# A change to a kernel

A Trainium2 kernel in raw Bass. Each change is traced through the code before it is run; then its result is given, and at the end why.

## The inputs

From the reference program:

~~~python
kernel_name = 'mk_conv_preact_d2_conv_nchw768_0a7936'
~~~

The reference program's inputs, by name, type and shape:

~~~text
x: float32 [16, 768, 32, 32]
L0_conv_W1: float32 [768, 768]
L0_conv_b1: float32 [768]
L0_conv_g1: float32 [768]
L0_conv_beta1: float32 [768]
L0_conv_W2: float32 [768, 768]
L0_conv_b2: float32 [768]
L0_conv_g2: float32 [768]
L0_conv_beta2: float32 [768]
L0_conv_W3: float32 [768, 768]
L0_conv_b3: float32 [768]
L1_conv_W: float32 [768, 768]
L1_conv_b: float32 [768]
~~~

## The kernel

This version passes the check below. Lines that stand in the diff are not repeated here, as marked.

~~~python
from contextlib import ExitStack
from typing import NamedTuple
import concourse.bass as bass
from concourse import mybir
F32 = mybir.dt.float32
F32R = mybir.dt.float32r
ALU = mybir.AluOpType
ACT = mybir.ActivationFunctionType
AX = mybir.AxisListType
P = 128
B, C, HW = 16, 768, 1024
T = C // P
CPG = C // 32
PPG = CPG // T
TOK = 256
TILES = HW // TOK
PAIRS = TILES // 2
LAYERS = 3
XCH = 512
XPIECES = range(T * HW // XCH)
RING = 3
EPS_LN = 1e-6
EPS_GN = 1e-5
PHASES = [(layer, 2 * pair + par, par) for pair in range(PAIRS) for layer in range(LAYERS) for par in range(2)]
NPH = len(PHASES)
# ... lines 26 to 36 stand in the diff
    slot: int
    use: object
    kind: str
def small_no(im, name):
    if im.kind == "first":
        return N_SETUP_SMALL + [u for u in SMALL if u not in PREV].index(name)
    base = N_SETUP_SMALL + len(SMALL) - len(PREV) + (im.i - 1) * len(SMALL)
    if im.kind == "end":
        return base - len(NEXT) + PREV.index(name)
    return base + (SMALL if im.kind == "mid" else [u for u in SMALL if u not in NEXT]).index(name)
def step_no(im, name):
    if im.kind == "setup":
        return ["x_mean", "x_spread"].index(name) + 1
    if im.kind == "first":
        return 2 + [s for s in STEPS if s not in PREV_STEPS].index(name) + 1
    base = 2 + len(STEPS) - len(PREV_STEPS) + (im.i - 1) * len(STEPS)
    if im.kind == "end":
        base = base - (len(STEPS) - len(PREV_STEPS))
    return base + STEPS.index(name) + 1
def program(nc, x, W1, b1, g1, beta1, W2, b2, g2, beta2, W3, b3, LW, Lb, out):
    x_v = x.rearrange("b (p t) h w -> b p t (h w)", p=P)
    out_v = out.rearrange("b (p t) h w -> b p t (h w)", p=P)
    ctx = ExitStack()
    with ctx:
        def sb(name, shape, dt=F32):
            return ctx.enter_context(nc.sbuf_tensor(name, shape, dt))
        def psum(name, shape):
            return ctx.enter_context(nc.psum_tensor(name, shape, F32))
        def sem(name):
            return ctx.enter_context(nc.semaphore(name))
        h = [psum(f"h{par}", [P, T, TOK]) for par in range(2)]
        small = psum("small", [P, 512])
        bc = psum("bc", [P, 512])
        w_hi = sb("w_hi", [P, LAYERS, T, T, P], F32R)
        w_lo = sb("w_lo", [P, LAYERS, T, T, P], F32R)
        lw = sb("lw", [P, T, T, P])
        x_sb = sb("x_sb", [P, 2, T, HW])
        a_hi = sb("a_hi", [P, 2, T, TOK], F32R)
        a_lo = sb("a_lo", [P, 2, T, TOK], F32R)
        t_ring = sb("t_ring", [P, RING, TOK])
        sq = sb("sq", [P, 2, TOK])
        sqsum = sb("sqsum", [P, TOK])
        diag = sb("diag", [P, TOK])
        ident = sb("ident", [P, P])
        ones = sb("ones", [P, P])
        gmean = sb("gmean", [P, P])
        vec = sb("vec", [P, 8, T])
        bias = [vec[:, 0, :], vec[:, 1, :], vec[:, 2, :]]
        gam = [vec[:, 3, :], vec[:, 4, :]]
        bet = [vec[:, 5, :], vec[:, 6, :]]
        lbias = vec[:, 7, :]
        xstat = sb("xstat", [P, T * HW // XCH, 6])
        ystat = sb("ystat", [P, T, TILES, 6])
        scal = sb("scal", [P, 58])
        ymean = scal[:, 0:12].rearrange("p (t a) -> p t a", t=T)
        gs = scal[:, 12:28].rearrange("p (w a) -> p w a", w=2)
        lnv = scal[:, 28:30]
# ... lines 94 to 99 stand in the diff
        x_loaded = [sem(f"x_loaded{s}") for s in range(2)]
        stored = [sem(f"stored{s}") for s in range(2)]
        const_ready = sem("const_ready")
        gm_ready = sem("gm_ready")
        wstep = sem("wstep")
        wt_ready = sem("wt_ready")
# ... lines 106 to 111 stand in the diff
        sq_used = sem("sq_used")
        small_ready = sem("small_ready")
        small_used = sem("small_used")
        rstd_ready = sem("rstd_ready")
        diag_ready = sem("diag_ready")
        bc_ready = sem("bc_ready")
        rb_ready = sem("rb_ready")
        t_ready = sem("t_ready")
        act_ready = sem("act_ready")
        hi_ready = sem("hi_ready")
        split_ready = sem("split_ready")
        x1_ready = sem("x1_ready")
        ystat_ready = sem("ystat_ready")
        xstat_ready = sem("xstat_ready")
        step = sem("step")
        grstd_ready = sem("grstd_ready")
        gx_ready = sem("gx_ready")
        xse_ready = sem("xse_ready")
        out_ready = sem("out_ready")
        def at(im, per_image, k):
            return im.i * per_image + k
        setup, end = Img(-1, 1, 0, "setup"), Img(B, 0, B // 2, "end")
        def wt_row(r):
            return h[r % 2][:, 0:C // TOK, :].rearrange("p a b -> p (a b)")
        def images(eng, first, mid, last):
            first(Img(0, 0, 0, "first"))
            with eng.Fori(0, (B - 2) // 2) as j:
                mid(Img(2 * j + 1, 1, j, "mid"))
                mid(Img(2 * j + 2, 0, j + 1, "mid"))
            last(Img(B - 1, 1, (B - 2) // 2, "last"))
        def after(im):
            return Img(im.i + 1, 1 - im.slot, im.use + im.slot, "")
        def before(im):
            return Img(im.i - 1, 1 - im.slot, im.use - 1 + im.slot, "")
# ... lines 146 to 167 stand in the diff
                for half in range(2):
                    sp.wait_ge(out_ready, at(im, T, 3 * half + 3))
                    sp.dma_start(out_v[im.i, :, 3 * half:3 * half + 3, :],
                                 x_sb[:, im.slot, 3 * half:3 * half + 3, :]).then_inc(stored[im.slot], 16)
            def image(im):
                prev = before(im)
                store(prev)
                if im.kind == "mid":
                    sp.wait_ge(stored[prev.slot], (prev.use + 1) * 32)
                    load_x(after(im))
            images(sp, lambda im: None, image, image)
            last = Img(B - 1, 1, (B - 2) // 2, "")
            store(last)
            sp.wait_ge(stored[0], B // 2 * 32)
            sp.wait_ge(stored[1], B // 2 * 32)
        @block.tensor
        def _(pe):
# ... lines 185 to 194 stand in the diff
                        pe.wait_ge(lw_ready, r - 1 - LAYERS * T)
# ... lines 196 to 214 stand in the diff
                for half in range(2):
                    mm = nc.tensor.matmul(small[:, half:half + 1], sqsum[:, half * P:(half + 1) * P], ones[:, 0:1],
                                          start=True, stop=True)
                mm.then_inc(small_ready, 1)
            def ln_broadcast(im, q):
# ... lines 220 to 249 stand in the diff
                if k - 2 in LN:
                    pe.wait_ge(t_ready, at(im, T * len(LN), T * LN.index(k - 2) + planes))
                elif k >= 2:
                    pe.wait_ge(x1_ready, at(im, T * TILES, T * PHASES[k - 2][1] + planes))
                elif im.kind != "first":
                    pe.wait_ge(x1_ready, at(im, T * TILES, T * (k - 2) + planes))
            def phase(im, k):
                layer, _, par = PHASES[k]
                for o in range(T):
                    if o % OPB == 0:
                        bank_free(im, k, o // OPB)
                    for c in range(T):
                        if o == 0:
                            pe.wait_ge(split_ready, at(im, NPH * T, k * T + c + 1))
                        hi, lo = a_hi[:, par, c, :], a_lo[:, par, c, :]
                        acc = h[par][:, o, :]
# ... lines 266 to 274 stand in the diff
            pe.wait_ge(lw_ready, T)
# ... lines 276 to 298 stand in the diff
                act.wait_ge(h_ready, at(im, NPH * BANKS, k * BANKS + o // OPB + 1))
                if o >= 2:
                    act.wait_ge(sq_used, at(im, 5 * len(LN), 5 * q + max(o - 2, 1)))
                elif not (im.kind == "first" and q == 0):
                    act.wait_ge(sq_used, at(im, 5 * len(LN), 5 * q - 1 + o))
                nc.scalar.activation(sq[:, o % 2, :], h[par][:, o, :], ACT.Square, bias=bias[layer][:, o:o + 1],
                                     scale=1.0).then_inc(sq_ready, 1)
            def spread(im, q):
                act.wait_ge(bc_ready, at(im, len(LN), q + 1))
                nc.scalar.activation(diag[:], bc[:, 0:TOK], ACT.Copy).then_inc(rb_ready, 1)
            def gelu(im, q, o):
                k = LN[q]
                layer = PHASES[k][0]
                act.wait_ge(t_ready, at(im, T * len(LN), T * q + o + 1))
# ... lines 313 to 324 stand in the diff
                if prev is not None:
                    square(im, prev, 4)
                    square(im, prev, 5)
                if k == 0:
                    prep(im, im, 1, 1, 0)
                    prep(im, im, 1, 1, 1)
                if k in (5, 6):
                    prep(im, im, k - 3, k + 1, 0)
                    prep(im, im, k - 3, k + 1, 1)
                if k == NPH - 1 and im.kind != "last":
                    prep(im, after(im), 0, NPH, 0)
                    prep(im, after(im), 0, NPH, 1)
                if this is not None:
                    square(im, this, 0)
                    square(im, this, 1)
                if prev is not None:
                    spread(im, prev)
                    for o in range(3):
                        gelu(im, prev, o)
                if this is not None:
                    square(im, this, 2)
                    square(im, this, 3)
                if prev is not None:
                    for o in range(3, T):
                        gelu(im, prev, o)
# ... lines 350 to 358 stand in the diff
            nc.gpsimd.memset(mhalf, -0.5).then_inc(const_ready, 1)
            nc.gpsimd.memset(ones[:], 1.0).then_inc(const_ready, 1)
            nc.gpsimd.memset(ident[:], 0.0).then_inc(const_ready, 1)
            nc.gpsimd.memset(gmean[:], 1.0 / PPG).then_inc(const_ready, 1)
            pool.wait_ge(const_ready, 4)
            nc.gpsimd.affine_select(out=ident[:], in_=ident[:], compare_op=ALU.not_equal, fill=1.0, base=0,
                                    pattern=[[-1, P]], channel_multiplier=1).then_inc(const_ready, 1)
            groups = gmean[:].rearrange("p (g r) -> p g r", r=PPG)
            nc.gpsimd.affine_select(out=groups, in_=groups, compare_op=ALU.is_ge, fill=0.0, base=0,
                                    pattern=[[-PPG, P // PPG], [0, PPG]], channel_multiplier=1).then_inc(gm_ready, 1)
            pool.wait_ge(gm_ready, 1)
            nc.gpsimd.affine_select(out=groups, in_=groups, compare_op=ALU.is_ge, fill=0.0, base=PPG - 1,
                                    pattern=[[PPG, P // PPG], [0, PPG]], channel_multiplier=-1).then_inc(const_ready, 1)
            def group_rstd(n, which):
                pool.wait_ge(small_used, n + 1)
                nc.gpsimd.tensor_tensor(gs[:, which, 6:7], gs[:, which, 5:6], mhalf[:, 0:1], ALU.pow) \
                    .then_inc(grstd_ready, 1)
            def add(im, q, n):
                value = at(im, T * len(LN), T * q + n + 2)
                pool.wait_ge(sq_ready, value)
                if n == 0:
                    if q > 0:
                        pool.wait_ge(small_used, small_no(im, f"ln{q - 1}") + 1)
                    elif im.kind != "first":
                        pool.wait_ge(small_used, small_no(im, "ln0") - len(NEXT))
                    nc.gpsimd.tensor_tensor(sqsum[:], sq[:, 0, :], sq[:, 1, :], ALU.add).then_inc(sq_used, 1)
                else:
                    pool.wait_ge(sq_used, at(im, 5 * len(LN), 5 * q + n))
                    nc.gpsimd.tensor_tensor(sqsum[:], sqsum[:], sq[:, (n + 1) % 2, :], ALU.add).then_inc(sq_used, 1)
            def ln_rstd(im, q):
                pool.wait_ge(small_used, small_no(im, f"ln{q}") + 1)
                nc.gpsimd.tensor_tensor(lnr, lnv, mhalf, ALU.pow).then_inc(rstd_ready, 1)
            def image(im):
                for k in range(NPH):
                    prev = LN.index(k - 1) if k - 1 in LN else None
                    this = LN.index(k) if k in LN else None
                    if prev is not None:
                        add(im, prev, 3)
                        add(im, prev, 4)
                        ln_rstd(im, prev)
                    if this is not None:
                        add(im, this, 0)
                    if k == 1 and im.kind != "first":
                        group_rstd(small_no(im, "g2"), 1)
                    if k == 10 and im.kind != "last":
                        group_rstd(small_no(im, "gx2"), 0)
                    if this is not None:
                        add(im, this, 1)
                        add(im, this, 2)
            group_rstd(3, 0)
            images(pool, image, image, image)
            group_rstd(small_no(end, "g2"), 1)
        @block.vector
        def _(dve):
# ... lines 413 to 441 stand in the diff
                nc.vector.bn_stats(xstat[:, n, :], x_sb[:, im.slot, t, piece * XCH:(piece + 1) * XCH]) \
                    .then_inc(xstat_ready, 1)
            def gn_mean(im, which, name):
                if which == 0:
                    dve.wait_ge(xstat_ready, (im.i + 2) * len(XPIECES))
                    dve.nop(nofuse=True)
                    stat = xstat[:].rearrange("p a b -> p (a b)")
                else:
                    dve.wait_ge(ystat_ready, im.i * T * TILES)
                    dve.nop(nofuse=True)
                    for t in range(T):
                        nc.vector.bn_aggr(ymean[:, t, :], ystat[:, t, :, :].rearrange("p a b -> p (a b)"))
                    stat = ystat[:].rearrange("p t a b -> p (t a b)")
                nc.vector.bn_aggr(gs[:, which, 0:2], stat).then_inc(step, 1)
            def gn_spread(im, which, n, name):
                mean, var, gmean_, dev, spread_ = (gs[:, which, c:c + 1] for c in range(5))
                dve.wait_ge(small_ready, n + 1)
                nc.vector.tensor_copy(gmean_, small[:, 0:1])
                nc.vector.tensor_tensor(dev, mean, small[:, 0:1], ALU.subtract).then_inc(small_used, 1)
                dve.wait_ge(small_used, n + 1)
                nc.vector.scalar_tensor_tensor(out=spread_, in0=dev, scalar=dev, in1=var, op0=ALU.mult,
                                               op1=ALU.add).then_inc(step, 1)
            def gn_var(im, which, n):
                dve.wait_ge(small_ready, n + 1)
                nc.vector.tensor_scalar(gs[:, which, 5:6], small[:, 0:1], EPS_GN, None, ALU.add) \
                    .then_inc(small_used, 1)
            def gn_shift(count):
                dve.wait_ge(grstd_ready, count)
                nc.vector.scalar_tensor_tensor(out=gs[:, 0, 7:8], in0=gs[:, 0, 2:3], scalar=-1.0, in1=gs[:, 0, 6:7],
                                               op0=ALU.mult, op1=ALU.mult).then_inc(gx_ready, 1)
            def squeeze_input(im):
# ... lines 473 to 484 stand in the diff
                dve.wait_ge(step, step_no(im, "gate"))
                nc.vector.tensor_scalar(z, z, gs[:, 1, 6:7], None, ALU.mult).then_inc(step, 1)
                dve.wait_ge(step, step_no(im, "gain"))
                nc.vector.tensor_scalar(gain, z, 1.0, None, ALU.add)
                nc.vector.tensor_scalar(shift, z, gs[:, 1, 2:3], -1.0, ALU.mult, ALU.mult).then_inc(step, 1)
                dve.wait_ge(step, step_no(im, "shift"))
            def excite(im, planes):
                for o in planes:
                    plane = x_sb[:, before(im).slot, o, :]
                    nc.vector.tensor_scalar(plane, plane, se[:, 2, o:o + 1], se[:, 3, o:o + 1], ALU.mult, ALU.add) \
                        .then_inc(out_ready, 1)
            def ln_var(im, q):
                dve.wait_ge(small_ready, small_no(im, f"ln{q}") + 1)
                nc.vector.tensor_scalar(lnv, small[:, 0:2], 1.0 / C, EPS_LN, ALU.mult, ALU.add) \
                    .then_inc(small_used, 1)
            def ln_diag(im, q):
                dve.wait_ge(rstd_ready, at(im, len(LN), q + 1))
                nc.vector.tensor_tensor(diag[:].rearrange("p (a b) -> p a b", a=2),
                                        ident[:].unsqueeze(1).to_broadcast([P, 2, P]),
                                        lnr.unsqueeze(2).to_broadcast([P, 2, P]), ALU.mult).then_inc(diag_ready, 1)
            def normalise(im, q, o):
                layer, _, par = PHASES[LN[q]]
                if o == 0:
                    dve.wait_ge(rb_ready, at(im, len(LN), q + 1))
                dve.wait_ge(split_ready, at(im, NPH * T, (LN[q] + 2) * T + o - RING + 1))
                nc.vector.scalar_tensor_tensor(out=t_ring[:, o % RING, :], in0=h[par][:, o, :],
                                               scalar=bias[layer][:, o:o + 1], in1=diag[:],
                                               op0=ALU.add, op1=ALU.mult).then_inc(t_ready, 1)
            def split(im, k, o, n, between=None):
                par = PHASES[k % NPH][2]
                src = t_ring[:, o % RING:o % RING + n, :]
                hi, lo = a_hi[:, par, o:o + n, :], a_lo[:, par, o:o + n, :]
                dve.wait_ge(act_ready, at(im, NPH * T, k * T + o + n))
                nc.vector.tensor_copy(hi, src).then_inc(hi_ready, n)
                if between:
                    between()
                dve.wait_ge(hi_ready, at(im, NPH * T, k * T + o + n))
                nc.vector.tensor_tensor(lo, src, hi.bitcast(F32), ALU.subtract).then_inc(split_ready, n)
            def x1(im, tile, o):
                k = [p[:2] for p in PHASES].index((LAYERS - 1, tile))
                xs = x_sb[:, im.slot, o, tile * TOK:(tile + 1) * TOK]
                if o == 0:
                    dve.wait_ge(h_ready, at(im, NPH * BANKS, (k + 1) * BANKS))
                nc.vector.scalar_tensor_tensor(out=xs, in0=h[PHASES[k][2]][:, o, :], scalar=bias[2][:, o:o + 1], in1=xs,
                                               op0=ALU.add, op1=ALU.add).then_inc(x1_ready, 1)
            def y_stats(im, tile, o):
                dve.wait_ge(x1_ready, at(im, T * TILES, T * tile + o + 1))
                nc.vector.bn_stats(ystat[:, o, tile, :], x_sb[:, im.slot, o, tile * TOK:(tile + 1) * TOK]) \
                    .then_inc(ystat_ready, 1)
            def finish_tile(im, tile, after_planes):
                for o in range(T):
                    x1(im, tile, o)
                    if o >= 1:
                        y_stats(im, tile, o - 1)
                    for f in after_planes.get(o, ()):
# ... lines 540 to 576 stand in the diff
                        split(im, 1, 3 * half, 3)
                elif k == NPH - 1 and im.kind == "last":
                    finish_tile(im, 2, {})
                else:
                    src, tile = (before(im), TILES - 1) if k == 0 else (im, PHASES[k - 1][1])
# ... lines 582 to 605 stand in the diff
        "L0_conv_beta2", "L0_conv_W3", "L0_conv_b3", "L1_conv_W", "L1_conv_b"]
def kernel(**inputs):
    import numpy as _np
    import concourse.bacc as _bacc
    from concourse import mybir as _mybir
    from concourse.bass_utils import run_bass_kernel_spmd as _run
    nc = _bacc.Bacc("TRN2", target_bir_lowering=False, num_devices=1)
    arrays, args = {}, []
    for name in _INS:
        a = _np.ascontiguousarray(inputs[name])
        arrays[f"in_{name}"] = a
        args.append(nc.dram_tensor(f"in_{name}", a.shape, _mybir.dt.from_np(a.dtype), kind="ExternalInput").ap())
    args.append(nc.dram_tensor("out_0", (B, C, 32, 32), _mybir.dt.float32, kind="ExternalOutput").ap())
    program(nc, *args)
    r = _run(nc, [arrays], core_ids=[0])
    return r.results[0]["out_0"]
~~~

## The check

Each version is built for the chip and then run in the instruction-level simulator with its race detector on. The run must end, and the outputs must be finite and agree with the reference within bounds. A version can fail by a data race, a semaphore race, a deadlock, NaN or inf, wrong values, a read of memory that it has not written, or a refusal by the build. The simulator fills memory that was never written with NaN and refuses most reads of bytes that still belong to an earlier tile.

## Change 1, to the kernel above

~~~diff
--- before.py
+++ after.py
@@ -26,11 +26,13 @@
 LN = [k for k in range(NPH) if PHASES[k][0] < LAYERS - 1]
 BANKS = T * TOK // 512
 OPB = T // BANKS
-PREV = ["g1", "g2", "se"]
+PREV = ["g1", "g2", "se0", "se1"]
 NEXT = ["gx1", "gx2"]
-SMALL = ["ln0", "g1", "g2", "ln1", "se", "ln2", "ln3", "ln4", "ln5", "ln6", "ln7", "gx1", "gx2"]
+SMALL = ["ln0", "g1", "g2", "ln1", "se0", "ln2", "se1", "ln3", "ln4", "ln5", "ln6", "ln7", "gx1", "gx2"]
 STEPS = ["y_mean", "y_spread", "z", "gate", "gain", "shift", "x_mean", "x_spread"]
 PREV_STEPS = STEPS[:6]
+HALVES = 2
+AT_LN_SUM, AT_LN_BC, AT_G1, AT_G2, AT_SE = 8, 15, 11, 20, 11
 N_SETUP_SMALL = 2 + 2
 class Img(NamedTuple):
     i: object
@@ -94,6 +96,7 @@
         lnr = scal[:, 30:32]
         mhalf = scal[:, 32:34]
         se = scal[:, 34:58].rearrange("p (w t) -> p w t", w=4)
+        sacc = t_ring[:].rearrange("p a b -> p (a b)")
         wmean = ystat[:].rearrange("p t a b -> p (t a b)")[:, 0:2 * T + 4]
         w_loaded = [sem(f"w_loaded{m}") for m in range(4)]
         vec_loaded = sem("vec_loaded")
@@ -106,6 +109,8 @@
         wt_used = sem("wt_used")
         wmean_ready = sem("wmean_ready")
         whi_ready = sem("whi_ready")
+        wsum_ready = sem("wsum_ready")
+        sacc_ready = sem("sacc_ready")
         lw_ready = sem("lw_ready")
         h_ready = sem("h_ready")
         sq_ready = sem("sq_ready")
@@ -146,22 +151,21 @@
         block = ctx.enter_context(nc.Block())
         @block.sync
         def _(sp):
-            def load_w(m, w, slot):
-                sp.dma_start(x_sb[:, slot, :, 0:C], w.rearrange("(p t) c -> p t c", p=P)).then_inc(w_loaded[m], 16)
+            def load_w(m, w, place):
+                sp.dma_start(place, w.rearrange("(p t) c -> p t c", p=P)).then_inc(w_loaded[m], 16)
             def load_x(im):
                 for half in range(2):
                     sp.dma_start(x_sb[:, im.slot, 3 * half:3 * half + 3, :],
                                  x_v[im.i, :, 3 * half:3 * half + 3, :]).then_inc(x_loaded[im.slot], 16)
-            load_w(0, W1, 1)
+            load_w(0, W1, x_sb[:, 1, :, 0:C])
             for n, v in enumerate((b1, b2, b3, g1, g2, beta1, beta2, Lb)):
                 sp.dma_start(vec[:, n, :], v.rearrange("(p t) -> p t", p=P)).then_inc(vec_loaded, 16)
-            load_w(1, W2, 0)
+            load_x(Img(0, 0, 0, ""))
+            load_w(1, W2, lw[:].rearrange("p a b c -> p a (b c)"))
             sp.wait_ge(wt_ready, T)
-            load_w(2, W3, 1)
-            sp.wait_ge(wt_ready, 2 * T)
-            load_x(Img(0, 0, 0, ""))
+            load_w(2, W3, x_sb[:, 1, :, 0:C])
             sp.wait_ge(wt_ready, 3 * T)
-            load_w(3, LW, 1)
+            load_w(3, LW, x_sb[:, 1, :, 0:C])
             sp.wait_ge(wt_ready, 4 * T)
             load_x(Img(1, 1, 0, ""))
             def store(im):
@@ -185,10 +189,14 @@
             def use_small(n):
                 if not (isinstance(n, int) and n == 0):
                     pe.wait_ge(small_used, n)
+            def group_sum(n, src, ready, value):
+                use_small(n)
+                pe.wait_ge(ready, value)
+                nc.tensor.matmul(small[:, 0:1], gmean[:], src, start=True, stop=True).then_inc(small_ready, 1)
             pe.wait_ge(const_ready, 6)
             for m in range(4):
                 pe.wait_ge(w_loaded[m], 16)
-                slot = (m + 1) % 2 if m < 3 else 1
+                rows = lw[:].rearrange("p a b c -> p a (b c)") if m == 1 else x_sb[:, 1, :, 0:C]
                 for tc in range(T):
                     r = m * T + tc
                     if r - 2 >= LAYERS * T:
@@ -196,19 +204,17 @@
                     elif r >= 2:
                         pe.wait_ge(wt_used, r - 1)
                     for to in range(T):
-                        mm = nc.tensor.transpose(wt_row(r)[:, to * P:(to + 1) * P], x_sb[:, slot, to, tc:C:T], ident[:])
+                        mm = nc.tensor.transpose(wt_row(r)[:, to * P:(to + 1) * P], rows[:, to, tc:C:T], ident[:])
                     mm.then_inc(wt_ready, 1)
+                    if m == 2 and tc == T // 2 - 1:
+                        group_sum(3, gs[:, 0, 4:5], step, step_no(setup, "x_spread"))
                 if m < 2:
                     use_small(m)
                     pe.wait_ge(wstep, m + 1)
                     nc.tensor.matmul(small[:, 0:1], ones[:], wmean[:, 2 * T + m:2 * T + m + 1], start=True, stop=True) \
                         .then_inc(small_ready, 1)
-            def group_sum(n, src, ready, value):
-                use_small(n)
-                pe.wait_ge(ready, value)
-                nc.tensor.matmul(small[:, 0:1], gmean[:], src, start=True, stop=True).then_inc(small_ready, 1)
-            group_sum(2, gs[:, 0, 0:1], step, step_no(setup, "x_mean"))
-            group_sum(3, gs[:, 0, 4:5], step, step_no(setup, "x_spread"))
+                if m == 1:
+                    group_sum(2, gs[:, 0, 0:1], step, step_no(setup, "x_mean"))
             def ln_sum(im, q):
                 use_small(small_no(im, f"ln{q}"))
                 pe.wait_ge(sq_used, at(im, 5 * len(LN), 5 * q + 5))
@@ -220,30 +226,29 @@
                 pe.wait_ge(diag_ready, at(im, len(LN), q + 1))
                 nc.tensor.matmul(bc[:, 0:TOK], ones[:], diag[:], start=True, stop=True).then_inc(bc_ready, 1)
             def squeeze(im, n):
-                use_small(n)
-                pe.wait_ge(xse_ready, im.i)
-                for to in range(T):
-                    for tc in range(T):
-                        mm = nc.tensor.matmul(small[:, to:to + 1], lw[:, tc, to, :], se[:, 0, tc:tc + 1],
-                                              start=(tc == 0), stop=(tc == T - 1))
+                use_small(small_no(im, f"se{n}"))
+                pe.wait_ge(sacc_ready, at(im, HALVES * T, (n + 1 - HALVES) * T))
+                for m in range(T // HALVES):
+                    to = n * (T // HALVES) + m
+                    mm = nc.tensor.matmul(small[:, m:m + 1], sacc[:, to * P:(to + 1) * P], ones[:, 0:1],
+                                          start=True, stop=True)
                 mm.then_inc(small_ready, 1)
             def extras(im, k, s):
-                if k - 1 in LN:
-                    if s == 0:
-                        ln_sum(im, LN.index(k - 1))
-                    if s == 2:
-                        ln_broadcast(im, LN.index(k - 1))
+                if k - 1 in LN and s == AT_LN_SUM:
+                    ln_sum(im, LN.index(k - 1))
+                if k - 1 in LN and s == AT_LN_BC:
+                    ln_broadcast(im, LN.index(k - 1))
                 if im.kind != "first":
-                    if (k, s) == (1, 0):
+                    if (k, s) == (1, AT_G1):
                         group_sum(small_no(im, "g1"), gs[:, 1, 0:1], step, step_no(im, "y_mean"))
-                    if (k, s) == (1, 2):
+                    if (k, s) == (1, AT_G2):
                         group_sum(small_no(im, "g2"), gs[:, 1, 4:5], step, step_no(im, "y_spread"))
-                    if (k, s) == (2, 3):
-                        squeeze(im, small_no(im, "se"))
+                    if k in (2, 3) and s == AT_SE:
+                        squeeze(im, k - 2)
                 if im.kind != "last":
-                    if (k, s) == (10, 0):
+                    if (k, s) == (10, AT_G1):
                         group_sum(small_no(im, "gx1"), gs[:, 0, 0:1], step, step_no(im, "x_mean"))
-                    if (k, s) == (10, 2):
+                    if (k, s) == (10, AT_G2):
                         group_sum(small_no(im, "gx2"), gs[:, 0, 4:5], step, step_no(im, "x_spread"))
             def bank_free(im, k, bank):
                 planes = (bank + 1) * OPB
@@ -266,9 +271,9 @@
                         nc.tensor.matmul(acc, w_hi[:, layer, c, o, :], hi, start=(c == 0), stop=False)
                         nc.tensor.matmul(acc, w_lo[:, layer, c, o, :], hi, start=False, stop=False)
                         mm = nc.tensor.matmul(acc, w_hi[:, layer, c, o, :], lo, start=False, stop=(c == T - 1))
-                    if o % OPB == OPB - 1:
-                        mm.then_inc(h_ready, 1)
-                    extras(im, k, o)
+                        if o % OPB == OPB - 1 and c == T - 1:
+                            mm.then_inc(h_ready, 1)
+                        extras(im, k, o * T + c + 1)
             def image(im):
                 for k in range(NPH):
                     phase(im, k)
@@ -276,23 +281,42 @@
             images(pe, image, image, image)
             group_sum(small_no(end, "g1"), gs[:, 1, 0:1], step, step_no(end, "y_mean"))
             group_sum(small_no(end, "g2"), gs[:, 1, 4:5], step, step_no(end, "y_spread"))
-            squeeze(end, small_no(end, "se"))
+            for n in range(HALVES):
+                squeeze(end, n)
         @block.scalar
         def _(act):
-            for m in range(4):
-                for tc in range(T):
-                    r = m * T + tc
+            def prep(im, src, tile, k, half):
+                act.wait_ge(gx_ready, src.i + 1)
+                if not (isinstance(im.i, int) and im.i == 0 and k == 0 and half == 0):
+                    act.wait_ge(split_ready, at(im, NPH * T, T * k + 3 * half))
+                nc.scalar.activation(t_ring[:], x_sb[:, src.slot, 3 * half:3 * half + 3, tile * TOK:(tile + 1) * TOK],
+                                     ACT.Identity, bias=gs[:, 0, 7:8], scale=gs[:, 0, 6:7]).then_inc(act_ready, 3)
+            def high(r):
+                m, tc = r // T, r % T
+                row = w_hi[:, m, tc, :, :].rearrange("p a b -> p (a b)")
+                if m < 2:
+                    act.wait_ge(wmean_ready, r + 1)
+                    nc.scalar.activation(row, wt_row(r), ACT.Identity, bias=wmean[:, r:r + 1], scale=1.0) \
+                        .then_inc(whi_ready, 1)
+                else:
                     act.wait_ge(wt_ready, r + 1)
-                    if m < 2:
-                        act.wait_ge(wmean_ready, r + 1)
-                        nc.scalar.activation(w_hi[:, m, tc, :, :].rearrange("p a b -> p (a b)"), wt_row(r),
-                                             ACT.Identity, bias=wmean[:, r:r + 1], scale=1.0).then_inc(whi_ready, 1)
-                    elif m == 2:
-                        nc.scalar.activation(w_hi[:, m, tc, :, :].rearrange("p a b -> p (a b)"), wt_row(r),
-                                             ACT.Copy).then_inc(whi_ready, 1)
-                    else:
-                        nc.scalar.activation(lw[:, tc, :, :].rearrange("p a b -> p (a b)"), wt_row(r),
-                                             ACT.Copy).then_inc(lw_ready, 1)
+                    nc.scalar.activation(row, wt_row(r), ACT.Copy).then_inc(whi_ready, 1)
+            for r in range(2 * T):
+                act.wait_ge(wt_ready, r + 1)
+                nc.scalar.activation(w_hi[:, r // T, r % T, :, :].rearrange("p a b -> p (a b)"), wt_row(r),
+                                     ACT.Identity, accum_out=wmean[:, r:r + 1]).then_inc(wsum_ready, 1)
+                if r >= 1:
+                    high(r - 1)
+            high(2 * T - 1)
+            first = Img(0, 0, 0, "first")
+            for tc in range(T):
+                high(2 * T + tc)
+                if tc - T // 2 + 1 in (0, 1):
+                    prep(first, first, 0, 0, tc - T // 2 + 1)
+            for tc in range(T):
+                act.wait_ge(wt_ready, 3 * T + tc + 1)
+                nc.scalar.activation(lw[:, tc, :, :].rearrange("p a b -> p (a b)"), wt_row(3 * T + tc), ACT.Copy) \
+                    .then_inc(lw_ready, 1)
             def square(im, q, o):
                 k = LN[q]
                 layer, _, par = PHASES[k]
@@ -313,12 +337,6 @@
                 t = t_ring[:, o % RING, :]
                 nc.scalar.activation(t, t, ACT.Gelu, bias=bet[layer][:, o:o + 1], scale=gam[layer][:, o:o + 1]) \
                     .then_inc(act_ready, 1)
-            def prep(im, src, tile, k, half):
-                act.wait_ge(gx_ready, src.i + 1)
-                if not (isinstance(im.i, int) and im.i == 0 and k == 0 and half == 0):
-                    act.wait_ge(split_ready, at(im, NPH * T, T * k + 3 * half))
-                nc.scalar.activation(t_ring[:], x_sb[:, src.slot, 3 * half:3 * half + 3, tile * TOK:(tile + 1) * TOK],
-                                     ACT.Identity, bias=gs[:, 0, 7:8], scale=gs[:, 0, 6:7]).then_inc(act_ready, 3)
             def phase(im, k):
                 prev = LN.index(k - 1) if k - 1 in LN else None
                 this = LN.index(k) if k in LN else None
@@ -350,9 +368,6 @@
             def image(im):
                 for k in range(NPH):
                     phase(im, k)
-            first = Img(0, 0, 0, "first")
-            for half in range(2):
-                prep(first, first, 0, 0, half)
             images(act, image, image, image)
         @block.gpsimd
         def _(pool):
@@ -413,29 +428,26 @@
             dve.wait_ge(vec_loaded, 8 * 16)
             for m in range(2):
                 nc.vector.reduce_sum(wmean[:, 2 * T + m:2 * T + m + 1], bias[m], AX.X).then_inc(wstep, 1)
-            for m in range(LAYERS):
-                for tc in range(T):
-                    r = m * T + tc
-                    dve.wait_ge(wt_ready, r + 1)
-                    hi = w_hi[:, m, tc, :, :].rearrange("p a b -> p (a b)").bitcast(F32)
-                    lo = w_lo[:, m, tc, :, :].rearrange("p a b -> p (a b)")
-                    if m < 2:
-                        mean = wmean[:, r:r + 1]
-                        nc.vector.reduce_sum(mean, wt_row(r), AX.X).then_inc(wstep, 1)
-                        dve.wait_ge(wstep, 2 + r + 1 + 2 * m)
-                        nc.vector.tensor_scalar(mean, mean, -1.0 / C, None, ALU.mult).then_inc(wmean_ready, 1)
-                        dve.wait_ge(whi_ready, r + 1)
-                        nc.vector.scalar_tensor_tensor(out=lo, in0=wt_row(r), scalar=mean, in1=hi,
-                                                       op0=ALU.add, op1=ALU.subtract).then_inc(wt_used, 1)
-                    else:
-                        dve.wait_ge(whi_ready, r + 1)
-                        nc.vector.tensor_tensor(lo, wt_row(r), hi, ALU.subtract).then_inc(wt_used, 1)
+            def minus_mean(r):
+                dve.wait_ge(wsum_ready, r + 1)
+                nc.vector.tensor_scalar(wmean[:, r:r + 1], wmean[:, r:r + 1], -1.0 / C, None, ALU.mult) \
+                    .then_inc(wmean_ready, 1)
+            def low(r):
+                m, tc = r // T, r % T
+                hi = w_hi[:, m, tc, :, :].rearrange("p a b -> p (a b)").bitcast(F32)
+                lo = w_lo[:, m, tc, :, :].rearrange("p a b -> p (a b)")
+                dve.wait_ge(whi_ready, r + 1)
                 if m < 2:
-                    mean = wmean[:, 2 * T + 2 + m:2 * T + 3 + m]
-                    dve.wait_ge(small_ready, m + 1)
-                    nc.vector.tensor_scalar(mean, small[:, 0:1], -1.0 / C, None, ALU.mult).then_inc(small_used, 1)
-                    dve.wait_ge(small_used, m + 1)
-                    nc.vector.tensor_scalar(bias[m], bias[m], mean, None, ALU.add).then_inc(wstep, 2)
+                    nc.vector.scalar_tensor_tensor(out=lo, in0=wt_row(r), scalar=wmean[:, r:r + 1], in1=hi,
+                                                   op0=ALU.add, op1=ALU.subtract).then_inc(wt_used, 1)
+                else:
+                    nc.vector.tensor_tensor(lo, wt_row(r), hi, ALU.subtract).then_inc(wt_used, 1)
+            def centre_bias(m):
+                mean = wmean[:, 2 * T + 2 + m:2 * T + 3 + m]
+                dve.wait_ge(small_ready, m + 1)
+                nc.vector.tensor_scalar(mean, small[:, 0:1], -1.0 / C, None, ALU.mult).then_inc(small_used, 1)
+                dve.wait_ge(small_used, m + 1)
+                nc.vector.tensor_scalar(bias[m], bias[m], mean, None, ALU.add).then_inc(wstep, 1)
             def x_stats(im, n):
                 t, piece = n // (HW // XCH), n % (HW // XCH)
                 dve.wait_ge(x_loaded[im.slot], (im.use + 1) * 32)
@@ -473,12 +485,30 @@
                 dve.wait_ge(grstd_ready, 2 * im.i + (im.kind != "end"))
                 nc.vector.tensor_scalar(se[:, 0, :], ymean[:, :, 0], gs[:, 1, 2:3], gs[:, 1, 6:7],
                                         ALU.subtract, ALU.mult).then_inc(xse_ready, 1)
+            def squeeze(im, n):
+                cols = slice(n * C // HALVES, (n + 1) * C // HALVES)
+                count = at(im, HALVES * T, (n - HALVES) * T)
+                for tc in range(T):
+                    w = lw[:, tc, :, :].rearrange("p a b -> p (a b)")[:, cols]
+                    if tc == 0:
+                        dve.wait_ge(xse_ready, im.i)
+                        last = im.i * NPH * T if im.kind == "end" else at(im, NPH * T, (3 + n) * T)
+                        dve.wait_ge(split_ready, last)
+                        nc.vector.tensor_scalar(sacc[:, cols], w, se[:, 0, tc:tc + 1], None, ALU.mult) \
+                            .then_inc(sacc_ready, 1)
+                    else:
+                        dve.wait_ge(sacc_ready, count + tc)
+                        nc.vector.scalar_tensor_tensor(out=sacc[:, cols], in0=w, scalar=se[:, 0, tc:tc + 1],
+                                                       in1=sacc[:, cols], op0=ALU.mult, op1=ALU.add) \
+                            .then_inc(sacc_ready, 1)
+            def squeeze_bias(im, n):
+                no, half = small_no(im, f"se{n}"), slice(n * T // HALVES, (n + 1) * T // HALVES)
+                dve.wait_ge(small_ready, no + 1)
+                nc.vector.tensor_tensor(se[:, 1, half], small[:, 0:T // HALVES], lbias[:, half], ALU.add) \
+                    .then_inc(small_used, 1)
             def gate(im):
-                n = small_no(im, "se")
                 z, gain, shift = se[:, 1, :], se[:, 2, :], se[:, 3, :]
-                dve.wait_ge(small_ready, n + 1)
-                nc.vector.tensor_tensor(z, small[:, 0:T], lbias, ALU.add).then_inc(small_used, 1)
-                dve.wait_ge(small_used, n + 1)
+                dve.wait_ge(small_used, small_no(im, f"se{HALVES - 1}") + 1)
                 nc.vector.tensor_scalar(z, z, 1.0 / 6.0, 0.5, ALU.mult, ALU.add).then_inc(step, 1)
                 dve.wait_ge(step, step_no(im, "z"))
                 nc.vector.tensor_scalar(z, z, 0.0, 1.0, ALU.max, ALU.min).then_inc(step, 1)
@@ -540,37 +570,43 @@
                         f()
                 y_stats(im, tile, T - 1)
             def phase(im, k):
+                prev, nxt = im.kind != "first", im.kind != "last"
                 if k - 1 in LN:
                     q = LN.index(k - 1)
+                    if k in (2, 3) and prev:
+                        squeeze(im, k - 2)
+                    if k in (8, 9) and nxt:
+                        for n in range(6 * (k - 8), 6 * (k - 8) + 4):
+                            x_stats(after(im), n)
                     ln_var(im, q)
-                    if k == 1 and im.kind != "first":
+                    if k == 1 and prev:
                         gn_spread(im, 1, small_no(im, "g1"), "y")
-                    if k == 10 and im.kind != "last":
+                    if k == 10 and nxt:
                         gn_spread(im, 0, small_no(im, "gx1"), "x")
                     ln_diag(im, q)
+                    if k in (2, 3) and prev:
+                        squeeze_bias(im, k - 2)
                     for o in range(RING):
                         normalise(im, q, o)
-                    if k == 1 and im.kind != "first":
-                        gn_var(im, 1, small_no(im, "g2"))
-                    if k == 10 and im.kind != "last":
-                        gn_var(im, 0, small_no(im, "gx2"))
                     for o in range(T):
                         ahead = o + RING - 1
                         split(im, k + 1, o, 1, (lambda: normalise(im, q, ahead)) if RING <= ahead < T else None)
-                    if k == 1 and im.kind != "first":
+                        if o == 1 and k == 1 and prev:
+                            gn_var(im, 1, small_no(im, "g2"))
+                        if o == 1 and k == 10 and nxt:
+                            gn_var(im, 0, small_no(im, "gx2"))
+                    if k == 1 and prev:
                         squeeze_input(im)
-                    if k == 2 and im.kind != "first":
+                    if k == 3 and prev:
                         gate(im)
-                    if k == 3 and im.kind != "first":
-                        excite(im, range(0, 3))
-                    if k == 4 and im.kind != "first":
-                        excite(im, range(3, T))
-                    if k in (7, 8, 9) and im.kind != "last":
-                        for n in range(4 * (k - 7), 4 * (k - 6)):
+                    if k == 4 and prev:
+                        excite(im, range(0, T // 2))
+                    if k in (8, 9) and nxt:
+                        for n in range(6 * (k - 8) + 4, 6 * (k - 8) + 6):
                             x_stats(after(im), n)
-                    if k == 9 and im.kind != "last":
+                    if k == 9 and nxt:
                         gn_mean(im, 0, "x")
-                    if k == 10 and im.kind != "last":
+                    if k == 10 and nxt:
                         gn_shift(2 * im.i + 2)
                 elif k == 0 and im.kind == "first":
                     for half in range(2):
@@ -582,24 +618,43 @@
                     finish_tile(src, tile, {3: [lambda: split(im, k + 1, 0, 3)], 4: [lambda: split(im, k + 1, 3, 3)]})
                     if k == 0:
                         gn_mean(im, 1, "y")
+                    if k == 5 and prev:
+                        excite(im, range(T // 2, T))
             def image(im):
                 for k in range(NPH):
                     phase(im, k)
+            def low_and_next_mean(r):
+                if r + 1 < 2 * T:
+                    minus_mean(r + 1)
+                low(r)
             first = Img(0, 0, 0, "first")
+            minus_mean(0)
+            for r in range(T):
+                low_and_next_mean(r)
+            centre_bias(0)
             for n in range(len(XPIECES)):
                 x_stats(first, n)
             gn_mean(setup, 0, "x")
+            for r in range(T, 2 * T):
+                low_and_next_mean(r)
+            centre_bias(1)
             gn_spread(setup, 0, 2, "x")
-            gn_var(setup, 0, 3)
-            gn_shift(1)
-            for half in range(2):
-                split(first, 0, 3 * half, 3)
+            for tc in range(T):
+                low(2 * T + tc)
+                if tc == T // 2 - 1:
+                    gn_var(setup, 0, 3)
+                    gn_shift(1)
+                if tc - T // 2 + 1 in (0, 1):
+                    split(first, 0, 3 * (tc - T // 2 + 1), 3)
             images(dve, image, image, image)
             finish_tile(Img(B - 1, 1, (B - 2) // 2, "last"), TILES - 1, {})
             gn_mean(end, 1, "y")
             gn_spread(end, 1, small_no(end, "g1"), "y")
             gn_var(end, 1, small_no(end, "g2"))
             squeeze_input(end)
+            for n in range(HALVES):
+                squeeze(end, n)
+                squeeze_bias(end, n)
             gate(end)
             excite(end, range(T))
 _INS = ["x", "L0_conv_W1", "L0_conv_b1", "L0_conv_g1", "L0_conv_beta1", "L0_conv_W2", "L0_conv_b2", "L0_conv_g2",
~~~

### Trace

1. The hunks, in order.
- Constants: `SMALL` goes from 13 to 14 names ("se" becomes `se0`, `se1`); `AT_*` slots are added.
- `sacc` aliases `t_ring` (768 fp32); semaphores `wsum_ready`, `sacc_ready` are added.
- sync: x0 loads before W2; W2 lands in `lw`; W1, W3 and LW land in `x_sb` slot 1.
- tensor: `group_sum(2)` and `(3)` move inside the weight loop; `squeeze` becomes 3 matmuls of `sacc` by `ones` per half; `extras` runs after every c.
- scalar: row sums by `accum_out` into `wmean`, `high`, and `prep` moved up.
- vector: `minus_mean`, `low`, `centre_bias`, `squeeze`, `squeeze_bias`; `x_stats`, `gn_var`, `gate` and `excite` move.

2. Who owns the load places? W1 in slot 1 is overwritten by W3 after `sp.wait_ge(wt_ready, T)`. LW follows at 3T and x1 at 4T. W2 in `lw` is [P,6,768], the same size as `lw`. ACT first writes `lw` after `wt_ready` >= 19, when rows 6..11 are transposed. x0 takes slot 0, where no weight lands now. Closed.

3. Do the setup rows cycle? ACT order is sum0, sum1, high0, sum2, high1. DVE order is minus_mean0, minus_mean1, low0, minus_mean2, low1.
- PE row 2 waits `wt_used` >= 1 (low0), which needs high0 and so `wmean_ready` 1: available.
- sum2 needs row 2, and minus_mean2 stands after low0: available.
- Middle, r=5: minus_mean6 needs sum6 and so row 6, which needs `wt_used` 5 (low4). PE also passes the m=0 matmul on `wstep` >= 1, set early. Then high5 and low5 go.
- Last, r=11: high(11) stands after the loop and low(11) needs only it.

No cycle.

4. Is the dropped `wstep` total a problem? It now ends at 2+1+1 = 4. The only remaining waits are `pe.wait_ge(wstep, m + 1)`, values 1 and 2, met by the two `reduce_sum`s. The old wait on 2+r+1+2m is removed with its block.

5. Is `wmean[:, r]` written before it is read? The ScalarE accumulator output writes it; DVE waits `wsum_ready` r+1 and scales it; ACT waits `wmean_ready` r+1 before using it as bias. `low(r)` waits `whi_ready` r+1, raised after that chain, so the stale-scalar hazard of the Trainium skill's VectorE page is covered by a semaphore. The first pass also writes the `w_hi` row; `high` rewrites it behind the same chain, before any reader. The alias with `ystat` ends before `y_stats` begins.

6. PSUM in setup: can DVE and ACT meet in one bank? ACT sum(r+1) uses h[(r+1)%2], the buffer of row r-1, but PE's row r+1 waits for low(r-1). ACT high(r) and DVE low(r) are ordered by `whi_ready`. `h` takes 3+3 banks, `small` and `bc` one each: 8. The Trainium skill's PSUM page makes a bank × quadrant the collision unit; every pair here is ordered.

7. Setup small uses.
- n=0 and n=1 are the bias means, `small_used` 1 and 2.
- `group_sum(2)` needs `small_used` 2 and `step` 1. DVE runs `gn_mean` before rows 6..11, then `centre_bias(1)`, then `gn_spread` waits `small_ready` 3.
- `group_sum(3)` after row 14 needs `small_used` 3 and `step` 2, both from `gn_spread`. Row 14 needs low(12), which follows `gn_spread`.
- `gn_var` waits `small_ready` 4 after low(14), the pool raises `grstd_ready` 1, and `gn_shift` raises `gx_ready` 1.
- ACT `prep` half 0 follows high(14); half 1 follows high(15) and waits `split_ready` 3, given by the split that DVE issues before low(15).

This closes.

8. Does the small numbering match issue order? LN = [0,1,2,3,6,7,8,9]. PE order: phase 1 ln0 (8), g1 (11), g2 (20); phase 2 ln1 (8), se0 (11); phase 3 ln2, se1; phase 4 ln3; phase 10 ln7, gx1, gx2. This equals `SMALL`. First image: 10 uses from 4. Mid image 1 starts at 4+14-4 = 14. End: the last image lacks two, so base-2. DVE increments `small_used` in the same order: ln_var, gn_spread, gn_var; ln_var, squeeze_bias. The pool's `small_no(im, "ln0") - len(NEXT)` still counts ln7 of the image before.

9. Does `gn_var` inside the split loop block? In phase 1 DVE waits for g2 at PE slot 20. PE needs `small_used` of g1 and `step` y_spread, both issued earlier by DVE, and bank frees from `x1_ready` of phase 0. Pool `group_rstd` stands after add n=0, so ACT squares 2 and 3 (wait 5q+1) proceed. No cycle. Phase 10 has its bank frees from q=6, normalised in phase 9.

10. Does `sacc` clash with `t_ring` users? n=0 writes columns 0..383 in phase 2 after `split_ready` 18: phases 0,1,2 are split, so gelu and the split reads are done. PE reads at slot 11; DVE waits `small_ready` in `squeeze_bias` before `normalise` overwrites. n=1 in phase 3 waits 24, issued in phase 2. ACT `prep` runs only in phases 0, 5, 6 and 11. At the end the wait is 16*72 = 1152, the exact total. Closed.

11. `sacc_ready`: image 1, n=0 has count 0, tc=1..5 wait 1..5, PE waits 6; n=1 has PE at 12. End: base 16*12-12 = 180, equal to 15 images × 12. Each in-place step waits for its predecessor.

12. Same value? `sacc[k, to*P+p]` is the sum over tc of lw times se; the product with `ones` sums k into `small[p, m]`, as before. The three matmuls use start=True on disjoint columns and never accumulate, so cleared bits do no harm. `lw` reaches DVE ordered through PE's `lw_ready` wait and `h_ready`. `se[:,0]` waits `xse_ready` >= im.i. `gate` waits `small_used` of se1, behind both halves.

13. Moved tail work: `excite` 0..2 in phase 4 and 3..5 in phase 5 (the else branch) give `out_ready` 3 and 6. SP stores, then loads the next image, and `x_stats` first wants it in phase 8: available. The ranges are 0..3, 4..5, 6..9, 10..11, twelve in all, as `gn_mean` in phase 9 expects. `step` order is unchanged, since gate in phase 3 lies between y_spread and x_mean.

14. Operands: DVE reads one PSUM input per instruction; `squeeze_bias` pairs PSUM with SBUF. The Trainium skill does not say whether the builder limits `accum_out` with an F32R output; it lists an accumulator output as ordinary for ACTIVATE. No SBUF is added.

15. Weighing: no fault followed from any step. The riskiest new access is `sacc` over `t_ring`, closed by `dve.wait_ge(split_ready, last)` before it and the `small_ready` wait in `squeeze_bias` after it. What remains is the builder's view of `accum_out`. The forecast is a pass.

Verdict before the run: it passes the check (chance of passing: 87 in 100).

### Result

The version passed the check.

## Why change 1 passed

A near version deadlocked:

~~~text
DeadlockException: Deadlock detected!
simulate(): machine quiescent with 50 timeline(s) still parked — deadlock:
  core 0 I-269: parked on SemWait { wait: SyncWait { sync_type: semaphore, id: 113, ant_name: Some("wt_used"), wait_mode: sem_ge_imm, wait_value: Some(13), wait_reg: None }, receive_overhead_ns: 29 }
~~~

From that version to this one:

~~~diff
--- before.py
+++ after.py
@@ -207,4 +207,6 @@
                         mm = nc.tensor.transpose(wt_row(r)[:, to * P:(to + 1) * P], rows[:, to, tc:C:T], ident[:])
                     mm.then_inc(wt_ready, 1)
+                    if m == 2 and tc == T // 2 - 1:
+                        group_sum(3, gs[:, 0, 4:5], step, step_no(setup, "x_spread"))
                 if m < 2:
                     use_small(m)
@@ -214,6 +216,4 @@
                 if m == 1:
                     group_sum(2, gs[:, 0, 0:1], step, step_no(setup, "x_mean"))
-                if m == 2:
-                    group_sum(3, gs[:, 0, 4:5], step, step_no(setup, "x_spread"))
             def ln_sum(im, q):
                 use_small(small_no(im, f"ln{q}"))
@@ -310,8 +310,8 @@
             high(2 * T - 1)
             first = Img(0, 0, 0, "first")
-            for half in range(2):
-                prep(first, first, 0, 0, half)
             for tc in range(T):
                 high(2 * T + tc)
+                if tc - T // 2 + 1 in (0, 1):
+                    prep(first, first, 0, 0, tc - T // 2 + 1)
             for tc in range(T):
                 act.wait_ge(wt_ready, 3 * T + tc + 1)
@@ -640,10 +640,11 @@
             centre_bias(1)
             gn_spread(setup, 0, 2, "x")
-            for r in range(2 * T, 3 * T):
-                low(r)
-            gn_var(setup, 0, 3)
-            gn_shift(1)
-            for half in range(2):
-                split(first, 0, 3 * half, 3)
+            for tc in range(T):
+                low(2 * T + tc)
+                if tc == T // 2 - 1:
+                    gn_var(setup, 0, 3)
+                    gn_shift(1)
+                if tc - T // 2 + 1 in (0, 1):
+                    split(first, 0, 3 * (tc - T // 2 + 1), 3)
             images(dve, image, image, image)
             finish_tile(Img(B - 1, 1, (B - 2) // 2, "last"), TILES - 1, {})
~~~

The riskiest place is setup over the W3 rows 12 to 17, where GroupNorm work is interleaved on three in-order queues. In the near version ACT issued both `prep` calls before `high(2 * T + tc)`.

- ACT waits at `act.wait_ge(gx_ready, src.i + 1)`, value 1.
- DVE gives that in `gn_shift(1)`, which stood after `low(12)` to `low(17)`. `low(12)` waits for `whi_ready` 13, which only `high(12)`, behind `prep` on ACT, can give.
- PE row 14 waits on `pe.wait_ge(wt_used, r - 1)`, value 13, which `low(12)` should give.

The message shows exactly `wt_used` parked at 13. That I-269 is PE's row 14 is likely, since the message names no engine.

Here `if tc - T // 2 + 1 in (0, 1)` puts `prep` half 0 after `high(14)` and half 1 after `high(15)`. DVE runs `gn_var` and `gn_shift` after `low(14)`, and its half splits after `low(14)` and `low(15)`. PE issues `group_sum(3)` after row 14, needing only `step` 2 and `small_used` 3, both given before `low(12)`.

The PE move matters too: with `group_sum(3)` left after row 17, `gn_var` would wait for it before `low(15)`, while row 17 needs `wt_used` 16 from `low(15)` (not run). The rule, that a queue stops at its unmet wait, comes from the code and the message.

On a chip. No chip run of this version is shown, and a pass in the simulator leaves that open.

The trace in hindsight. Step 7 decided it: it placed `group_sum(3)` after row 14, `gn_shift` after low(14), `prep` half 0 behind high(14), and half 1 behind high(15) with `split_ready` 3. These recount correctly, and they are the lines in which the near version differs. Steps 3, 8, 10 and 11 also recount: `wt_used` 5 for row 6, base 14 for image 1, 1152 splits, `sacc_ready` 180 at the end. Step 14 left open whether the builder takes `accum_out` with an F32R output; the pass settles that for this build. Step 15 called `sacc` over `t_ring` the riskiest access, but the near failure lay in the setup order that step 7 had already closed.

To carry over. When statistics work is interleaved with a buffer-recycling weight loop on several in-order queues, place each wait on every queue and check that its producer does not stand behind a row whose buffer release needs work queued after that wait.
